# A change to a kernel

A Trainium2 kernel in raw Bass. Each change is traced through the code before it is run; then its result is given, and at the end why.

## The inputs

From the reference program:

~~~python
kernel_name = 'mk_gnn_ffn_d2_gnn_r32_83e154'
~~~

The reference program's inputs, by name, type and shape:

~~~text
x: float32 [3125, 256]
src: int32 [53125]
dst: int32 [53125]
edge_attr_32: float32 [53125, 32]
L0_gnn_Wq: float32 [256, 256]
L0_gnn_bq: float32 [256]
L0_gnn_Wk: float32 [256, 256]
L0_gnn_bk: float32 [256]
L0_gnn_Wv: float32 [256, 256]
L0_gnn_bv: float32 [256]
L0_gnn_Wo: float32 [256, 256]
L0_gnn_bo: float32 [256]
L0_ffn_Wr: float32 [256, 8]
L0_ffn_br: float32 [8]
L0_ffn_ln_g: float32 [8, 256]
L0_ffn_ln_b: float32 [8, 256]
L0_ffn_W1: float32 [8, 256, 1024]
L0_ffn_b1: float32 [8, 1024]
L0_ffn_W2: float32 [8, 1024, 256]
L0_ffn_b2: float32 [8, 256]
L1_gnn_W0: float32 [256, 256]
L1_gnn_a_src0: float32 [4, 64]
L1_gnn_a_dst0: float32 [4, 64]
L1_gnn_b0: float32 [256]
L1_gnn_W1: float32 [256, 256]
L1_gnn_a_src1: float32 [4, 64]
L1_gnn_a_dst1: float32 [4, 64]
L1_gnn_b1: float32 [256]
L1_ffn_sW1: float32 [256, 256]
L1_ffn_sb1: float32 [256]
L1_ffn_sW2: float32 [256, 128]
L1_ffn_sb2: float32 [128]
L1_ffn_sW3: float32 [128, 256]
L1_ffn_sb3: float32 [256]
L1_ffn_eW1: float32 [4, 256, 128]
L1_ffn_eb1: float32 [4, 128]
L1_ffn_eW2: float32 [4, 128, 64]
L1_ffn_eb2: float32 [4, 64]
L1_ffn_eW3: float32 [4, 64, 256]
L1_ffn_eb3: float32 [4, 256]
L1_ffn_gW: float32 [256, 4]
L1_ffn_gb: float32 [4]
~~~

## The kernel

This version passes the check below. Parts that the changes do not touch are left out, as marked.

~~~python
import concourse.bass as bass
from concourse import mybir
from contextlib import ExitStack
import numpy as np
F32, BF16, F16, I32 = mybir.dt.float32, mybir.dt.bfloat16, mybir.dt.float16, mybir.dt.int32
ALU, ACT, AX = mybir.AluOpType, mybir.ActivationFunctionType, mybir.AxisListType
P = 128
N_NODES, N_EDGES = 3125, 53125
NT = -(-N_NODES // P)
NPAD = NT * P
DUMMY = 15 * P
TABLE_ROWS = NPAD + P
# ... lines 13 to 15 left out
EX = ROWE // P
# ... lines 17 to 20 left out
SLOTS = 4
# ... lines 22 to 48 left out
    def sb(self, name, shape, dt=F32):
        return self.stack.enter_context(self.nc.sbuf_tensor(f"{self.name}_{name}", shape, dt))
    def ps(self, name, shape, dt=F32):
        return self.stack.enter_context(self.nc.psum_tensor(f"{self.name}_{name}", shape, dt))
    def sem(self, name):
        self.sems.append(self.nc.alloc_semaphore(name=f"{self.name}_{name}"))
        return self.sems[-1]
# ... lines 56 to 102 left out
        turn = [[m.ps(f"turn{i}{k}", [P, EX, P]) for k in range(3)] for i in range(2)]
# ... lines 104 to 108 left out
        edges_in, cut_done, cast_f, cast_b, valued, turned = (
            [m.sem(f"{x}{i}") for i in range(2)] for x in ("edges_in", "cut_done", "cast_f", "cast_b", "valued", "turned"))
# ... lines 111 to 170 left out
            def _(pe):
                for i in range(2):
                    for k in range(3):
                        if k < 2:
                            pe.wait_ge(cast_f[i], k + 1)
                        else:
                            pe.wait_ge(valued[i], 3)
                        for x in range(EX):
                            last = pe.transpose(turn[i][k][:, x, 0:EROWS], part_f[i][:, k, x * P:(x + 1) * P], c.ident[0:EROWS, 0:EROWS])
                        last.then_inc(turned[i], 1)
def build_neighbour_table(nc, c, g, x_in=None, x_rows=None):
    ROUNDS, PAIRS = g.rounds, g.rounds // TAIL_ROUNDS
    MIN_FULL, MAX_FULL = chunk_limits(ROUNDS)
    XC = EX * CHAINS
    with Mem(nc, f"ix{g.name}") as m:
# ... lines 186 to 300 left out
                def _(pool):
                    pool.memset(start[:, 0, :], 0.0).then_inc(started, 1)
                    pool.wait_ge(counted, 1)
                    for k in range(1, XC):
                        pool.wait_ge(started, k)
                        pool.tensor_tensor(start[:, k, :], start[:, k - 1, :], counts[:, k - 1, :], ALU.add).then_inc(started, 1)
                    pool.wait_ge(maxed, 1)
                    pool.partition_all_reduce(mdeg[:, :], sdeg[:, :], P, RMAX).then_inc(maxed, 1)
                @block.scalar
                def _(act):
                    act.wait_ge(laned, 1)
                    act.activation(fixed[:, :, 1, :], rank_f[:, 0, :].unsqueeze(1).to_broadcast([P, XC, NT]), ACT.Copy).then_inc(lanes_set, 1)
                    act.wait_ge(based, 1)
                    act.activation(fixed[:, :, 0, :], start[:, :, :], ACT.Copy).then_inc(halved, 1)
                    act.wait_ge(lanes_set, 1)
# ... lines 316 to 342 left out
        with Mem(nc, f"ixb{g.name}") as b:
# ... lines 344 to 369 left out
            with nc.Block() as block:
# ... lines 371 to 401 left out
                def _(act):
                    act.wait_ge(run_set, 2)
                    act.sem_inc(earlier_ready, 2)
                    with act.Fori(0, EU) as u:
                        for x in range(EX):
                            s = u * EX + (x + 1)
                            k = x % 2
                            act.activation(snap[:, x, :, :], of_x(run, x).rearrange("p (q t) -> p q t", t=NT), ACT.Copy).then_inc(snapped, 1)
                            act.wait_ge(same_ready, s)
                            act.activation(earlier[:, k, :, :], same[:, k, :, :], ACT.Relu, bias=c.minus1[:, 0:1]).then_inc(earlier_ready, 1)
                @block.vector
                def _(dve):
# ... lines 414 to 455 left out
                    def row(u, uk, i, first):
# ... lines 457 to 473 left out
                def _(pe):
# ... lines 475 to 498 left out
                    def row(u, uk, i, first):
# ... lines 500 to 515 left out
        with Mem(nc, f"ixc{g.name}") as d:
# ... lines 517 to 527 left out
            seq, made, valued, summed, stored = (d.sem(x) for x in ("seq", "made", "valued", "summed", "stored"))
            at_tile = lambda n, r: place[:, :, :, :, :].rearrange("p u x q r -> p (u x q) r")[:, bass.ds(n, 1), r:r + 1].rearrange("p a r -> p (a r)")
            values = g.val_c[:, :, :, :].rearrange("p u x q -> p (u x q)")
            with nc.Block() as block:
# ... lines 532 to 557 left out
                def _(pool):
                    if x_in is not None:
                        pool.wait_ge(row_known, 4)
                        for k in range(NT // GROUP):
# ... lines 562 to 567 left out
                            for t in range(GROUP * k, GROUP * (k + 1)):
                                n = P if t < NT - 1 else N_NODES - (NT - 1) * P
                                pool.indirect_dma_start(out=x_ordered[0:n, first + t % GROUP, :], out_offset=None, in_=x_in,
                                                        in_offset=bass.IndirectOffsetOnAxis(ap=row_i[0:n, t:t + 1], axis=0)).then_inc(x_loaded[k % 2], 16)
# ... lines 572 to 575 left out
                def _(act):
                    wins = act.value_load(g.counts[0:1, 2:3], min_val=1, max_val=MAX_WIN)
                    with act.Fori(0, wins) as w:
                        with act.Fori(0, ETILES // BATCH) as i:
                            for k in range(BATCH):
                                n = w * ETILES + i * BATCH + k
                                act.wait_ge(made, n * 2 + 2)
                                act.activation(oh_p[k % RING][:, :], oh_l[k % RING][:, :], ACT.Copy,
                                               scale=values[:, bass.ds(i * BATCH + k, 1)]).then_inc(valued, 1)
# ... lines 585 to 599 left out
                def _(sp):
                    sp.sem_inc(stored, 16)
                    wins = sp.value_load(g.counts[0:1, 2:3], min_val=1, max_val=MAX_WIN)
                    with sp.Fori(0, wins) as w:
                        sp.wait_ge(g.window_ready, w + 2)
                        sp.sem_inc(g.passed, 1)
                        sp.dma_start(g.neighbours[:, bass.ds(w * WIN, WIN)], table_i[:, :]).then_inc(stored, 16)
                    sp.wait_ge(stored, 16 * wins + 16)
                    sp.sem_inc(g.passed, 1)
D = 256
KC = D // P
GROUP = 5
EPS = 1e-5
def each_tile(eng, body, peel=1):
    with eng.Fori(0, (NT - peel) // 2) as i:
        for s in range(2):
            body(i * 2 + s, s)
    for t in range(NT - peel, NT):
        body(t, t % 2)
def norm_stats(nc, c, name, x, mean, inv):
    with Mem(nc, name) as m:
        stats = m.sb("stats", [P, NT, 6])
        std = m.sb("std", [P, NT])
        stat_done, aggr_done, std_done, inv_done = (m.sem(s) for s in ("stat", "aggr", "std", "inv"))
        with nc.Block() as block:
            @block.vector
            def _(dve):
                for t in range(NT):
                    dve.bn_stats(stats[:, t, :], x[:, t, :]).then_inc(stat_done, 1)
                dve.wait_ge(stat_done, NT)
                for t in range(NT):
                    dve.bn_aggr(mean[:, t, :], stats[:, t, :]).then_inc(aggr_done, 1)
                dve.wait_ge(std_done, 1)
                dve.reciprocal(inv[:, :], std[:, :]).then_inc(inv_done, 1)
                dve.wait_ge(inv_done, 1)
            @block.scalar
            def _(act):
                act.wait_ge(aggr_done, NT)
                act.activation(std[:, :], mean[:, :, 1], ACT.Sqrt, bias=c.eps[:, 0:1]).then_inc(std_done, 1)
def normalise(dve, out, x, mean, inv, t):
    if isinstance(t, int):
        return dve.tensor_scalar(out, x[:, t, :], mean[:, t, 0:1], inv[:, t:t + 1], ALU.subtract, ALU.mult)
    return dve.tensor_scalar(out, x[:, bass.ds(t, 1), :].rearrange("p a f -> p (a f)"),
                             mean[:, bass.ds(t, 1), 0:1].rearrange("p a f -> p (a f)"), inv[:, bass.ds(t, 1)],
                             ALU.subtract, ALU.mult)
def layernorm(nc, c, name, x, out):
    with Mem(nc, name) as m:
        mean, inv = m.sb("mean", [P, NT, 2]), m.sb("inv", [P, NT])
        norm_stats(nc, c, name + "s", x, mean, inv)
        normed = m.sem("normed")
        with nc.Block() as block:
            @block.vector
            def _(dve):
# ... lines 653 to 753 stand in the diff
    av = dh + 1
    v0 = D + h if qk else 0
    act_rounds = 2 if qk else 0
    dve_rounds = ROUNDS - act_rounds
    early = GROUP if qk else NT
    groups = NT // GROUP
    with Mem(nc, name) as m:
        rows = m.sb("rows", [P, SLOTS, ROUNDS, width])
        acc = m.sb("acc", [P, NT, h, av])
# ... lines 763 to 767 left out
        wv = m.sb("wv", [P, SLOTS, ROUNDS + (1 if qk else 0), h, av])
        recip = m.sb("recip", [P, 2, NT, h])
        part = m.ps("part", [P, SLOTS, 512])
        exps = None if qk else m.ps("exps", [P, SLOTS, 64])
        exps_of = lambda k: exps[:, k, 0:(ROUNDS + 1) * h].rearrange("p (r h) -> p r h", h=h)
        prod = m.sb("prod", [P, ROUNDS, D + h]) if qk else m.sb("prod", [P, ROUNDS, h])
        bias_bc = None if qk else m.sb("bias_bc", [P, D])
        idx_in = [m.sem(f"idx_in{k}") for k in range(SLOTS)]
        gathered = [m.sem(f"gathered{k}") for k in range(SLOTS)]
        (own_in, own_rest, chunk_ready, multiplied, summed, maxed, shifted, exped, weighted, act_weighted, peaked, kept, part_sum,
         rescaled, added, state_set, normed, scattered, passed, biased, gelued, bias_in, list_in, list_seen, den) = (
# ... lines 779 to 784 stand in the diff
            tail_cols = eng.value_load(g.counts[0:1, 1:2], min_val=TAIL_ROUNDS, max_val=TAIL_ROUNDS * (PAIRS - 1) * NT)
            full = eng.snap((full + (SLOTS - 1)) // SLOTS)
            return full, eng.snap(full + (tail_cols + (TAIL_ROUNDS * SLOTS - 1)) // (TAIL_ROUNDS * SLOTS))
        with nc.Block(no_gpsimd_drain=True) as block:
            @block.sync
            def _(sp):
# ... lines 791 to 810 left out
                if not qk:
                    sp.dma_start(bias_bc[:, :], bias_row.rearrange("(a n) -> a n", a=1).to_broadcast([P, D])).then_inc(bias_in, 16)
# ... lines 813 to 817 left out
                if begin is not None:
# ... lines 819 to 834 left out
            def _(pool):
                def gather_own(ts, sem):
                    for t in ts:
                        pool.indirect_dma_start(out=own[:, t, :], out_offset=None, in_=own_table,
                                                in_offset=bass.IndirectOffsetOnAxis(ap=g.order[:, t:t + 1], axis=0)).then_inc(sem, 16)
                def gather_block(i, rounds):
                    for k in range(SLOTS):
                        pool.wait_ge(idx_in[k], i * 16 + 16)
                        pool.wait_ge(weighted, i * SLOTS + (k + 1))
# ... lines 844 to 846 left out
                        for r in range(rounds):
                            pool.indirect_dma_start(out=rows[:, k, r * ROUNDS // rounds, :], out_offset=None, in_=table,
                                                    in_offset=bass.IndirectOffsetOnAxis(ap=idx[:, k, r:r + 1], axis=0)).then_inc(gathered[k], 16)
                if own_table is not None:
                    gather_own(range(early), own_in)
                gather_block(0, ROUNDS)
                if own_table is not None:
# ... lines 854 to 858 left out
                    gather_block(i, TAIL_ROUNDS)
                for t in range(NT if out_table is not None else 0):
                    if t % GROUP == 0:
                        pool.wait_ge(normed if qk else gelued, t // GROUP + 1)
                    pool.indirect_dma_start(out=out_table, out_offset=bass.IndirectOffsetOnAxis(ap=g.order[:, t:t + 1], axis=0),
# ... lines 864 to 871 stand in the diff
                if qk:
                    dve.memset(peak[:, :, :], -1.0e30).then_inc(state_set, 1)
                    dve.memset(acc[:, :, :, :], 0.0).then_inc(state_set, 1)
                    dve.wait_ge(state_set, 2)
                    dve.wait_ge(own_in, 16 * early)
                else:
                    if own_table is not None:
                        dve.wait_ge(own_in, 16 * NT)
                    dve.tensor_tensor(recip[:, 0, :, :], own[:, :, HW:HW + h], own[:, :, HW + h:HW + 2 * h], ALU.add).then_inc(state_set, 1)
                    dve.tensor_copy(acc[:, :, :, :].rearrange("p t h f -> p t (h f)"), own[:, :, 0:HW]).then_inc(state_set, 1)
# ... lines 882 to 891 stand in the diff
                def begin_scores(k, n, t, rounds):
                    at = slice(0, ROUNDS, ROUNDS // rounds)
                    row, of_row = rows[:, k, at, :], prod[:, at, :]
                    dve.wait_ge(kept, n)
                    dve.tensor_copy(score[:, k, ROUNDS:ROUNDS + 1, :], peak[:, bass.ds(t, 1), :]).then_inc(peaked, 1)
                    dve.wait_ge(chunk_ready, n)
                    if qk:
                        q = own[:, bass.ds(t, 1), :].to_broadcast([P, rounds, D + h])
                        dve.tensor_tensor(of_row, row[:, :, 0:D + h], q, ALU.mult).then_inc(multiplied, 1)
                    else:
                        dve.tensor_tensor(of_row, row[:, :, HW:HW + h], own[:, bass.ds(t, 1), HW + h:HW + 2 * h].to_broadcast([P, rounds, h]),
                                          ALU.add).then_inc(multiplied, 1)
                def sum_scores(k, n, rounds):
                    at = slice(0, ROUNDS, ROUNDS // rounds)
                    s, of_row = score[:, k, at, :], prod[:, at, :]
                    dve.wait_ge(multiplied, n)
                    if qk:
                        dve.tensor_reduce(s, of_row.rearrange("p r (h d) -> p r h d", d=av), AX.X, ALU.add).then_inc(summed, 1)
# ... lines 910 to 916 left out
                def shift_scores(k, n, t, rounds):
# ... lines 918 to 920 left out
                    dve.tensor_copy(peak[:, bass.ds(t, 1), :], new_peak[:, k, :, :]).then_inc(kept, 1)
                def weight_chunk(k, n, rounds):
                    at = slice(0, dve_rounds, ROUNDS // rounds)
                    dve.wait_ge(exped, n)
                    if not qk:
                        dve.tensor_tensor(wv[:, k, at, :, :], rows[:, k, at, 0:HW].rearrange("p r (h f) -> p r h f", f=av),
                                          exps_of(k)[:, at, :].unsqueeze(3).to_broadcast([P, wv[:, k, at, :, :].shape[1], h, av]), ALU.mult).then_inc(weighted, 1)
                        return
                    row, w = rows[:, k, at, v0:v0 + D], wv[:, k, at, :, :]
                    dve.tensor_tensor(w[:, :, :, 0:dh], row.rearrange("p r (h d) -> p r h d", d=dh),
                                      w[:, :, :, dh:dh + 1].to_broadcast([P, w.shape[1], h, dh]), ALU.mult).then_inc(weighted, 1)
                def rescale(k, n, t):
                    a = acc[:, bass.ds(t, 1), :, :].rearrange("p a h f -> p (a h) f")
                    dve.wait_ge(added, n)
                    factor = wv[:, k, ROUNDS, :, dh:dh + 1] if qk else exps_of(k)[:, ROUNDS, :].unsqueeze(2)
                    dve.tensor_tensor(a, a, factor.to_broadcast([P, h, av]), ALU.mult).then_inc(rescaled, 1)
                def accumulate(k, n, t):
                    a = acc[:, bass.ds(t, 1), :, :].rearrange("p a h f -> p (a h f)")
                    dve.wait_ge(rescaled, n)
                    dve.wait_ge(part_sum, n)
                    dve.tensor_tensor(a, a, part[:, k, 0:h * av], ALU.add).then_inc(added, 1)
# ... lines 942 to 973 left out
                    accumulate(SLOTS - 1 - back, last + (2 - back), t_back)
                dve.wait_ge(added, last + 3)
                dve.tensor_scalar(recip[:, 0, :, :], acc[:, :, :, dh], 1.0e-30, None, ALU.max).then_inc(den, 1)
                dve.wait_ge(den, 1)
                dve.reciprocal(recip[:, 1, :, :], recip[:, 0, :, :]).then_inc(den, 1)
# ... lines 979 to 984 stand in the diff
                                      recip[:, 1, part_t, :].unsqueeze(3).to_broadcast([P, GROUP, h, dh]), ALU.mult).then_inc(normed, 1)
                    if not qk:
# ... lines 987 to 992 stand in the diff
                def weigh_block(i, rounds):
                    step = ROUNDS // rounds
                    for k in range(SLOTS):
                        n = act.snap(i * SLOTS + (k + 1))
                        act.wait_ge(shifted, n)
                        act.activation(wv[:, k, 0:ROUNDS + 1:step, :, dh] if qk else exps_of(k)[:, 0:ROUNDS + 1:step, :], score[:, k, 0:ROUNDS + 1:step, :], ACT.Exp).then_inc(exped, 1)
# ... lines 999 to 1002 left out
                        elif act_rounds:
                            act.wait_ge(exped, n)
                            for r in of_act:
                                for e in range(h):
                                    last = act.activation(wv[:, k, r, e, 0:dh], rows[:, k, r, v0 + e * dh:v0 + (e + 1) * dh], ACT.Copy,
                                                          scale=wv[:, k, r, e, dh:dh + 1])
                            last.then_inc(act_weighted, 1)
                full, blocks = blocks_of(act)
                with act.Fori(0, full) as i:
# ... lines 1012 to 1022 stand in the diff
                def sum_block(i, rounds):
                    for k in range(SLOTS):
                        pe.wait_ge(weighted, i * SLOTS + (k + 1 + SLOTS))
                        if act_rounds:
                            pe.wait_ge(act_weighted, i * SLOTS + (k + 1 + SLOTS))
                        for r in range(0, ROUNDS, ROUNDS // rounds):
                            last = pe.matmul(part[:, k, 0:h * av], c.ident[:, :], wv[:, k, r, :, :].rearrange("p h f -> p (h f)"),
                                             start=(r == 0), stop=(r == ROUNDS - ROUNDS // rounds))
                        last.then_inc(part_sum, 1)
                full, blocks = blocks_of(pe)
                with pe.Fori(0, full) as i:
# ... lines 1034 to 1039 stand in the diff
    t = GROUP * k
    s = t + (1 if t >= DUMMY // P else 0)
    return slice(s, s + GROUP)
NE, HID = 8, 1024
HC = HID // P
A_ROWS = 2 * NPAD
MAX_SLOT_TILES = 57
SLOT_COLS = 60
def top_two(nc, c, name, logits, top, idx_f):
    with Mem(nc, name) as m:
        top8, idx8 = m.sb("top8", [P, NT, 8]), m.sb("idx8", [P, NT, 8], mybir.dt.uint32)
        maxed, found, copied = m.sem("maxed"), m.sem("found"), m.sem("copied")
        with nc.Block() as block:
            @block.vector
            def _(dve):
                for t in range(NT):
                    dve.max(top8[:, t, :], logits[:, t, :]).then_inc(maxed, 1)
                dve.wait_ge(maxed, NT)
                for t in range(NT):
                    dve.max_index(idx8[:, t, :], top8[:, t, :], logits[:, t, :]).then_inc(found, 1)
                dve.wait_ge(found, NT)
                dve.tensor_copy(idx_f[:, :, :], idx8[:, :, 0:2]).then_inc(copied, 1)
                dve.tensor_copy(top[:, :, :], top8[:, :, 0:2]).then_inc(copied, 1)
                dve.wait_ge(copied, 2)
def route(nc, c, r, logits):
    with Mem(nc, "rt") as m:
# ... lines 1066 to 1070 left out
        counts_ps, before_ps = m.ps("counts", [P, 512]), m.ps("before", [P, 512])
# ... lines 1072 to 1083 left out
        chain, ready, expd, summed, made, placed = (m.sem(x) for x in ("chain", "ready", "expd", "summed", "made", "placed"))
        with nc.Block() as block:
            @block.gpsimd
            def _(pool):
                pool.iota(node_f[:, :], pattern=[[P, NT]], base=0, channel_multiplier=1,
                          allow_small_or_imprecise_dtypes=True).then_inc(ready, 1)
            @block.scalar
            def _(act):
                act.wait_ge(ready, 2)
                act.activation(e2[:, :], diff[:, :], ACT.Exp).then_inc(expd, 1)
# ... lines 1094 to 1149 left out
            def _(pe):
                pe.wait_ge(ready, 3)
                flat = chosen[:, 2, :, :].rearrange("p t e -> p (t e)")
                pe.matmul(counts_ps[:, 0:NT * NE], c.ones[:, :], flat, start=True, stop=True)
                pe.matmul(before_ps[:, 0:NT * NE], c.before[:, :], flat, start=True, stop=True).then_inc(summed, 1)
                pe.matmul(slots_ps[:, :], c.zeros[:, 0:P], c.zeros[:, 0:SLOT_COLS], start=True, stop=True).then_inc(placed, 2)
                with pe.Fori(0, NT) as t:
                    for k in range(2):
                        pe.wait_ge(made, t * 4 + 2 * (k + 1))
                        pe.matmul(slots_ps[:, :], oh_lane[:, k, :], oh_tile[:, k, :], start=False, stop=True,
                                  skip_group_check=True).then_inc(placed, 1)
def experts(nc, c, r, xn_rows, y_rows, w):
    with Mem(nc, "ex") as m:
# ... lines 1163 to 1170 left out
        turn, up, down = m.ps("turn", [P, 512]), m.ps("up", [P, HC // 2, 512]), m.ps("down", [P, 2, 512])
        w_in = [m.sem(f"w_in{k}") for k in range(2)]
        (arrived, node_set, turned, scaled, up_done, act_done, down_done, y_ready, y_free, y_stored, bias_in, passed) = (
            m.sem(s) for s in ("arrived", "node_set", "turned", "scaled", "up_done", "act_done", "down_done",
                               "y_ready", "y_free", "y_stored", "bias_in", "passed"))
        def first_tile(eng, e, least=0):
            return eng.value_load(r.first_tile[0:1, bass.ds(e, 1)], min_val=least, max_val=MAX_SLOT_TILES)
        with nc.Block(no_gpsimd_drain=True) as block:
# ... lines 1179 to 1196 left out
            def _(pool):
                total = first_tile(pool, NE, NE)
                def gather(n):
# ... lines 1200 to 1203 left out
                    pool.indirect_dma_start(out=x_in[:, :], out_offset=None, in_=xn_rows,
                                            in_offset=bass.IndirectOffsetOnAxis(ap=node_at[:, :], axis=0)).then_inc(arrived, 16)
                def store(n, first=False):
                    pool.wait_ge(y_ready, n + 3)
                    if not first:
                        pool.wait_ge(y_stored, n * 16)
                    pool.sem_inc(y_free, 1)
                    pool.dma_start(y_rows[bass.ds(n, 1), :, :].rearrange("a p f -> (a p) f"),
                                   y[:, bass.ds(n % 2, 1), :].rearrange("p a f -> p (a f)")).then_inc(y_stored, 16)
# ... lines 1213 to 1243 left out
            def _(pe):
                def turn_tile(n):
                    pe.wait_ge(arrived, n * 16 + 16)
                    for h in range(KC):
                        last = pe.transpose(turn[:, h * P:(h + 1) * P], x_in[:, h * P:(h + 1) * P], c.ident[:, :])
                    last.then_inc(turned, 1)
# ... lines 1250 to 1272 left out
            def _(act):
                total = first_tile(act, NE)
                act.wait_ge(bias_in, 64)
                with act.Fori(0, total) as n:
                    e = act.value_load(r.expert[0:1, bass.ds(n, 1)], min_val=0, max_val=NE - 1)
                    for q in range(HC):
                        if q % 2 == 0:
                            act.wait_ge(up_done, n * (HC // 2) + (q // 2 + 1))
                        act.activation(hid[:, q, :], up[:, q // 2, (q % 2) * P:(q % 2 + 1) * P], ACT.Gelu, bias=b1[:, bass.ds(e, 1), q]).then_inc(act_done, 1)
def combine_and_project(nc, c, r, order, y_rows, x, w_exts, vectors, owns, h_rows):
    n, groups, h_out = len(w_exts), NT // GROUP, owns[0]
# ... lines 1284 to 1287 left out
        rows, a_t = m.sb("rows", [P, GROUP, D]), m.sb("a_t", [P, 2, KC, P])
# ... lines 1289 to 1291 left out
        turn, prod = m.ps("turn", [P, 2, 512]), m.ps("prod", [P, 2, 512])
        arrived = [m.sem(f"arrived{k}") for k in range(groups)]
        (ones_set, w_turned, w_copied, w_mult, extended, added, counted, averaged, rooted, inverted, normed, turned, copied, multiplied, taken, stored) = (
            m.sem(s) for s in ("ones_set", "w_turned", "w_copied", "w_mult", "extended", "added", "counted", "averaged", "rooted", "inverted", "normed",
                               "turned", "copied", "multiplied", "taken", "stored"))
        with nc.Block(no_gpsimd_drain=True) as block:
# ... lines 1298 to 1300 left out
                def scatter(j):
                    for t in range(GROUP * j, GROUP * (j + 1)):
                        pool.wait_ge(taken, 2 * t + 2)
                        pool.indirect_dma_start(out=h_rows, out_offset=bass.IndirectOffsetOnAxis(ap=order[:, t:t + 1], axis=0),
                                                in_=h_out[:, t, :], in_offset=None).then_inc(stored, 16)
# ... lines 1306 to 1378 left out
                def turn_tile(t):
                    pe.wait_ge(normed, t + 1)
                    if t >= 2:
                        pe.wait_ge(copied, t - 1)
                    for h in range(KC):
                        last = pe.transpose(turn[:, t % 2, h * P:(h + 1) * P], rows[:, t % GROUP, h * P:(h + 1) * P], c.ident[:, :])
                    last.then_inc(turned, 1)
                def multiply(t):
                    pe.wait_ge(copied, t + 1)
                    if t >= 2:
                        pe.wait_ge(taken, 2 * t - 2)
                    for h in range(KC):
                        last = pe.matmul(prod[:, t % 2, 0:GW], a_t[:, t % 2, h, :], w_exts[0][:, h, :], start=(h == 0), stop=(h == KC - 1))
                    last.then_inc(multiplied, 1)
# ... lines 1393 to 1399 left out
GH, GC = 4, 64
HW = GH * (GC + 1)
TW = HW + 2 * GH
GW = D + 2 * GH
QH = 8
QW = D + QH
KVW = QW + D
E2, SH2, EH1, EH2 = 4, 128, 128, 64
def finish(nc, c, x, own, gw, gb, w, out, out_row):
    groups, TURNS = NT // GROUP, ((0, 1), (2, 3), (4,))
    UP, DOWN = KC + E2, 1 + E2 // 2
    of = lambda k: slice(GROUP * k, GROUP * (k + 1))
    with Mem(nc, "f") as m:
# ... lines 1413 to 1421 left out
        rows = m.sb("rows", [P, GROUP, D])
# ... lines 1423 to 1433 left out
        turn = m.ps("turn", [P, 512])
# ... lines 1435 to 1443 left out
        with nc.Block(no_gpsimd_drain=True) as block:
# ... lines 1445 to 1556 left out
            def _(act):
# ... lines 1558 to 1576 left out
                for t in range(NT):
                    k, j, s = t // GROUP, t % GROUP, t % 2
                    ahead = k + 1 < groups
                    for q in range(UP):
                        if q % 2 == 0:
                            act.wait_ge(up1, t * (UP // 2) + (q // 2 + 1))
                        act.activation(h1[:, s, q, :], p1[:, q // 2, (q % 2) * P:(q % 2 + 1) * P], ACT.Relu,
                                       bias=bias1[:, q:q + 1]).then_inc(act1, 1)
# ... lines 1585 to 1704 left out
def program(nc, a, out):
    Mem.past.clear()
    dram = lambda name, shape, dt=F32: nc.dram_tensor(name, shape, dt, kind="Internal").ap()
    with Mem(nc, "all") as m:
        c = Names()
        c.lane_f, c.iota_f = m.sb("lane_f", [P, 1]), m.sb("iota_f", [P, WIN])
        c.ident, c.before, c.ones = (m.sb(x, [P, P]) for x in ("ident", "before", "ones"))
# ... lines 1712 to 1728 left out
        h_rows = [dram(f"h_rows{i}", (TABLE_ROWS, TW)) for i in range(2)]
# ... lines 1730 to 1733 left out
        with Mem(nc, "edges") as e:
# ... lines 1735 to 1738 left out
            with Mem(nc, "qkv") as q:
                x_all = q.sb("x_all", [P, NT, D])
                qkv_w, qkv_b = q.sb("w", [P, KC, 3 * D]), q.sb("bias", [P, 3 * D])
                x_loaded, w_ready = [q.sem(f"x_loaded{k}") for k in range(NT // GROUP)], q.sem("w_ready")
                part_b, key_stored = [q.sb(f"part_b{i}", [EROWS, 3, ROWE], BF16) for i in range(2)], q.sem("key_stored")
# ... lines 1744 to 1751 left out
            for g, other in zip(graphs, graphs[::-1]):
                g.val_c = other.value_of
                build_neighbour_table(nc, c, g, *((a.x, x_rows) if g is graphs[1] else ()))
# ... lines 1755 to 1758 left out
        ga = [m.sb(f"ga{i}", [P, KC, GW]) for i in range(2)]
        vectors = [m.sb(f"vectors{i}", [P, KC, 2 * GH]) for i in range(2)]
        with Mem(nc, "first") as first:
            wo, bo = first.sb("wo", [P, KC, D]), first.sb("bo", [P, D])
            row_f = first.sb("row_f", [P, 2, NT])
            weights_in = first.sem("weights_in")
# ... lines 1765 to 1767 left out
            for i, (v, s_src, s_dst) in enumerate(((a.gW0, a.a_src0, a.a_dst0), (a.gW1, a.a_src1, a.a_dst1))):
                loads.append((ga[i][:, :, 0:D], by_half(v)))
                for k, s in enumerate((s_src, s_dst)):
                    for h in range(GH):
                        late.append((vectors[i][(h % 2) * GC:(h % 2 + 1) * GC, h // 2, k * GH + h:k * GH + h + 1],
                                     s[h, :].rearrange("(c o) -> c o", o=1)))
            with Mem(nc, "at") as p:
                own = p.sb("own", [P, NT, QW])
                attend(nc, c, graphs[0], "att", QH, own, q_rows, kv_rows, KVW, att_rows, True, begin=(loads, late, vectors, weights_in))
            xn_rows = dram("xn_rows", (NPAD, D))
            add_and_norm(nc, c, att_rows, graphs[1].order, row_f, out_row, wo, bo, wr, br, weights_in, 16 * (len(loads) + len(late)), x, logits, xn_rows)
# ... lines 1779 to 1781 left out
        route(nc, c, r, logits)
        w = Names()
        w.w1, w.w2, w.b1, w.b2, w.ln_g, w.ln_b = a.W1, a.W2, a.b1, a.b2, a.ln_g, a.ln_b
        experts(nc, c, r, xn_rows, y_rows, w)
        g = graphs[1]
# ... lines 1787 to 1800 stand in the diff
    groups = NT // GROUP
    of = lambda k: slice(GROUP * k, GROUP * (k + 1))
    hd, half = D // QH, 3 * D // 2
    q_scale = float(hd ** -0.5)
    with Mem(nc, "qk") as m:
# ... lines 1806 to 1808 left out
        rows, a_t = m.sb("rows", [P, 2 * GROUP, D]), m.sb("a_t", [P, 2, KC, P])
        turn, prod = m.ps("turn", [P, 2, 512]), m.ps("prod", [P, 2, 2, 512])
        fill = {}
        for _, width, low in fills:
            if (width, str(low)) not in fill:
                fill[width, str(low)] = m.sb(f"fill{len(fill)}", [P, width]), low
        n_low = sum(low is not None for _, low in fill.values())
        (cleared, lowered, filled, counted, averaged, rooted, inverted, normed, turned, copied, multiplied, taken, stored) = (
            m.sem(s) for s in ("cleared", "lowered", "filled", "counted", "averaged", "rooted", "inverted", "normed", "turned", "copied",
                               "multiplied", "taken", "stored"))
        def heads(rows):
            return rows.rearrange("p t (h d) -> p t h d", d=hd + 1)
        def by_head(cols):
            return cols.rearrange("p (h d) -> p h d", d=hd)
        with nc.Block() as block:
            @block.sync
            def _(sp):
                sp.wait_ge(lowered, n_low)
                for table, width, low in fills:
                    sp.dma_start(table, fill[width, str(low)][0][:, :]).then_inc(filled, 16)
                for k in range(groups):
                    sp.wait_ge(taken, GROUP * (k + 1))
                    sp.dma_start(tiles(q_rows, QW)[:, table_tiles(k), :], q_all[:, of(k), :]).then_inc(stored, 16)
                    sp.dma_start(tiles(kv_rows, KVW)[:, table_tiles(k), :], kv_all[:, of(k), :]).then_inc(stored, 16)
                sp.wait_ge(filled, 16 * len(fills))
                sp.wait_ge(key_stored, 32)
                sp.wait_ge(stored, 32 * groups)
            @block.vector
            def _(dve):
# ... lines 1838 to 1845 left out
                def norm_tile(t):
                    dve.wait_ge(inverted, t // GROUP + 1)
                    if t >= 2 * GROUP:
                        dve.wait_ge(turned, t - 2 * GROUP + 1)
# ... lines 1850 to 1910 left out
            def _(pe):
                def turn_tile(t):
                    pe.wait_ge(normed, t + 1)
                    if t >= 2:
                        pe.wait_ge(copied, t - 1)
                    for h in range(KC):
                        last = pe.transpose(turn[:, t % 2, h * P:(h + 1) * P], rows[:, t % (2 * GROUP), h * P:(h + 1) * P], c.ident[:, :])
                    last.then_inc(turned, 1)
# ... lines 1919 to 1932 left out
def add_and_norm(nc, c, att_rows, order, row_f, out_row, wo, bo, wr, br, weights_in, all_weights, x, logits, xn_rows):
    groups = NT // GROUP
# ... lines 1935 to 1937 left out
    with Mem(nc, "an") as m:
        att, xt, xn = (m.sb(s, [P, NT, D]) for s in ("att", "xt", "xn"))
        a_t = m.sb("a_t", [P, 2, KC, P])
# ... lines 1941 to 1943 left out
        turn = m.ps("turn", [P, 2, 512])
        prod = m.ps("prod", [P, GROUP, 512])
        scores = m.ps("scores", [P, 512])
        loaded = [m.sem(f"loaded{k}") for k in range(groups)]
        row_known, biased, turned, copied, used, added, scored, stored = (
            m.sem(s) for s in ("row_known", "biased", "turned", "copied", "used", "added", "scored", "stored"))
        counted, averaged, rooted, inverted, normed = ([m.sem(f"{s}{i}") for i in range(2)] for s in ("counted", "averaged", "rooted", "inverted", "normed"))
        with nc.Block(no_gpsimd_drain=True) as block:
            @block.sync
            def _(sp):
                for k in range(groups):
                    sp.wait_ge(normed[1], GROUP * (k + 1))
                    sp.dma_start(xn_rows[GROUP * k * P:GROUP * (k + 1) * P, :].rearrange("(t p) f -> p t f", p=P), xn[:, of(k), :]).then_inc(stored, 16)
                sp.wait_ge(stored, 16 * groups)
            @block.gpsimd
            def _(pool):
                for t in range(NT):
                    pool.indirect_dma_start(out=att[:, t, :], out_offset=None, in_=att_rows,
                                            in_offset=bass.IndirectOffsetOnAxis(ap=order[:, t:t + 1], axis=0)).then_inc(loaded[t // GROUP], 16)
            @block.tensor
            def _(pe):
                def turn_tile(rows, n):
                    if n >= 2:
                        pe.wait_ge(copied, n - 1)
                    for h in range(KC):
                        last = pe.transpose(turn[:, n % 2, h * P:(h + 1) * P], rows[:, h * P:(h + 1) * P], c.ident[:, :])
                    last.then_inc(turned, 1)
# ... lines 1971 to 2108 left out
~~~

## The check

Each version is built for the chip and then run in the instruction-level simulator with its race detector on. The run must end, and the outputs must be finite and agree with the reference within bounds. A version can fail by a data race, a semaphore race, a deadlock, NaN or inf, wrong values, a read of memory that it has not written, or a refusal by the build. The simulator fills memory that was never written with NaN and refuses most reads of bytes that still belong to an earlier tile.

## Change 1, to the kernel above

~~~diff
--- before.py
+++ after.py
@@ -653,101 +653,7 @@
                 for t in range(NT):
                     normalise(dve, out[:, t, :], x, mean, inv, t).then_inc(normed, 1)
                 dve.wait_ge(normed, NT)
-def project(nc, c, name, weights, bias, n_out, banks, a=None, norm=None, take_dve=None, store=None, n_stores=0, load=None,
-            scatter=None):
-    with Mem(nc, name) as m:
-        rows = m.sb("rows", [P, 2, D])
-        a_t = m.sb("a_t", [P, 2, KC, P])
-        turn = m.ps("turn", [P, 2, 512])
-        prod = m.ps("prod", [P, 2, banks, 512])
-        per = n_out // banks
-        loaded = [m.sem(f"loaded{k}") for k in range(NT // GROUP)]
-        tiles_in, staged, turned, copied, multiplied, taken, stored = (
-            m.sem(s) for s in ("tiles_in", "staged", "turned", "copied", "mult", "taken", "stored"))
-        scattered = m.sem("scattered")
-        def stage(eng, t, s):
-            eng.wait_ge(turned, t + 1)
-            if norm is not None:
-                normalise(eng, rows[:, s, :], *norm, t).then_inc(staged, 1)
-                return
-            if load is not None:
-                eng.wait_ge(tiles_in, t + 1)
-            eng.activation(rows[:, s, :], a[:, bass.ds(t, 1), :].rearrange("p a f -> p (a f)"), ACT.Copy).then_inc(staged, 1)
-        with nc.Block(no_gpsimd_drain=True) as block:
-            @block.sync
-            def _(sp):
-                if load is not None:
-                    for k in range(NT // GROUP):
-                        load(sp, k).then_inc(loaded[k], 16)
-                    for k in range(NT // GROUP):
-                        sp.wait_ge(loaded[k], 16)
-                        sp.sem_inc(tiles_in, GROUP)
-                if store is not None:
-                    for k in range(NT // GROUP):
-                        sp.wait_ge(taken, GROUP * (k + 1) + 2)
-                        for ins in store(sp, k):
-                            ins.then_inc(stored, 16)
-                    sp.wait_ge(stored, 16 * (NT // GROUP) * n_stores)
-            @block.gpsimd
-            def _(pool):
-                if scatter is not None:
-                    for t in range(NT):
-                        pool.wait_ge(taken, t + 3)
-                        scatter(pool, t).then_inc(scattered, 16)
-                    pool.wait_ge(scattered, 16 * NT)
-            @block.tensor
-            def _(pe):
-                pe.sem_inc(multiplied, 2)
-                pe.sem_inc(turned, 2)
-                def turn_tile(t, s):
-                    pe.wait_ge(staged, t + 1)
-                    pe.wait_ge(copied, t + 1)
-                    for h in range(KC):
-                        last = pe.transpose(turn[:, s, h * P:(h + 1) * P], rows[:, s, h * P:(h + 1) * P], c.ident[:, :])
-                    last.then_inc(turned, 1)
-                def multiply(t, s):
-                    pe.wait_ge(copied, t + 3)
-                    pe.wait_ge(taken, t + 1)
-                    for b in range(banks):
-                        out = prod[:, s, b, 0:per]
-                        for h in range(KC):
-                            last = pe.matmul(out, a_t[:, s, h, :], weights[:, h, b * per:(b + 1) * per],
-                                             start=(h == 0), stop=(bias is None and h == KC - 1))
-                        if bias is not None:
-                            last = pe.matmul(out, c.ones[0:1, :], bias[0:1, b * per:(b + 1) * per], start=False, stop=True)
-                    last.then_inc(multiplied, 1)
-                def tile(t, s):
-                    if not (isinstance(t, int) and t == NT - 1):
-                        turn_tile(t + 1, 1 - s)
-                    multiply(t, s)
-                turn_tile(0, 0)
-                each_tile(pe, tile)
-            @block.scalar
-            def _(act):
-                act.sem_inc(copied, 2)
-                def tile(t, s):
-                    act.wait_ge(turned, t + 3)
-                    act.wait_ge(multiplied, t + 1)
-                    act.activation(a_t[:, s, :, :].rearrange("p h n -> p (h n)"), turn[:, s, 0:D], ACT.Copy).then_inc(copied, 1)
-                    if norm is None and not (isinstance(t, int) and t + 2 >= NT):
-                        stage(act, t + 2, s)
-                if norm is None:
-                    for t in range(2):
-                        stage(act, t, t)
-                each_tile(act, tile, peel=3)
-            @block.vector
-            def _(dve):
-                dve.sem_inc(taken, 2)
-                def tile(t, s):
-                    if norm is not None and not (isinstance(t, int) and t + 2 >= NT):
-                        stage(dve, t + 2, s)
-                    dve.wait_ge(multiplied, t + 3)
-                    take_dve(dve, t, prod[:, s, :, :]).then_inc(taken, 1)
-                if norm is not None:
-                    for t in range(2):
-                        stage(dve, t, t)
-                each_tile(dve, tile, peel=3)
-def attend(nc, c, g, name, heads, own, own_table, table, width, out_table, qk, bias_row=None, begin=None):
+def attend(nc, c, g, name, heads, own, own_table, table, width, out_table, qk, bias_row=None, begin=None, onward=None):
     ROUNDS, PAIRS = g.rounds, g.rounds // TAIL_ROUNDS
     MIN_FULL, MAX_FULL = chunk_limits(ROUNDS)
     h, dh = heads, D // heads
@@ -779,6 +685,10 @@
             m.sem(s) for s in ("own_in", "own_rest", "chunk_ready", "multiplied", "summed", "maxed", "shifted",
                                "exped", "weighted", "act_weighted", "peaked", "kept", "part_sum", "rescaled", "added", "state_set",
                                "normed", "scattered", "passed", "biased", "gelued", "bias_in", "list_in", "list_seen", "den"))
+        if onward is not None:
+            next_w, next_own, next_rows = onward
+            a_t = m.sb("a_t", [P, 2, KC, P])
+            turned, copied, multiplied, taken, sent = (m.sem(s) for s in ("turned", "copied", "mult", "taken", "sent"))
         vectors_cleared = m.sem("vectors_cleared") if begin is not None else None
         def blocks_of(eng):
             full = eng.value_load(g.counts[0:1, 0:1], min_val=MIN_FULL, max_val=MAX_FULL)
@@ -864,8 +774,18 @@
                                             in_=own[:, t, 0:D], in_offset=None).then_inc(scattered, 16)
                 if out_table is not None:
                     pool.wait_ge(scattered, 16 * NT)
+                if onward is not None:
+                    for t in range(NT):
+                        pool.wait_ge(taken, t + 1)
+                        pool.indirect_dma_start(out=next_rows, out_offset=bass.IndirectOffsetOnAxis(ap=g.order[:, t:t + 1], axis=0),
+                                                in_=next_own[:, t, :], in_offset=None).then_inc(sent, 16)
+                    pool.wait_ge(sent, 16 * NT)
             @block.vector
             def _(dve):
+                dve.sem_inc(weighted, SLOTS)
+                dve.sem_inc(added, 3)
+                dve.sem_inc(rescaled, 2)
+                dve.sem_inc(kept, 1)
                 if begin is not None:
                     for buf in begin[2]:
                         dve.memset(buf[:, :, :], 0.0).then_inc(vectors_cleared, 1)
@@ -882,10 +802,6 @@
                     dve.wait_ge(state_set, 2)
                     dve.scalar_tensor_tensor(peak[:, :, :], recip[:, 0, :, :], 0.2, recip[:, 0, :, :], ALU.mult, ALU.max).then_inc(state_set, 1)
                     dve.wait_ge(state_set, 3)
-                dve.sem_inc(weighted, SLOTS)
-                dve.sem_inc(added, 3)
-                dve.sem_inc(rescaled, 2)
-                dve.sem_inc(kept, 1)
                 full, blocks = blocks_of(dve)
                 def tile_at(at):
                     return dve.value_load(listed[0:1, bass.ds(at, 1), 0], min_val=0, max_val=NT - 1)
@@ -979,6 +895,12 @@
                 dve.wait_ge(den, 2)
                 if not qk:
                     dve.wait_ge(bias_in, 16)
+                def take_group(k):
+                    for t in range(GROUP * k, GROUP * (k + 1)):
+                        prod_t = part[:, 2 + t % 2, 0:GW]
+                        dve.wait_ge(multiplied, t + 1)
+                        dve.tensor_copy(next_own[:, t, 0:HW].rearrange("p (h f) -> p h f", f=av)[:, :, 0:dh], prod_t[:, 0:D].rearrange("p (h f) -> p h f", f=dh))
+                        dve.tensor_copy(next_own[:, t, HW:TW], prod_t[:, D:GW]).then_inc(taken, 1)
                 for k in range(groups):
                     part_t = slice(GROUP * k, GROUP * (k + 1))
                     dve.tensor_tensor(own[:, part_t, 0:D].rearrange("p t (h d) -> p t h d", d=dh), acc[:, part_t, :, 0:dh],
@@ -987,6 +909,10 @@
                         dve.wait_ge(normed, k + 1)
                         dve.tensor_tensor(own[:, part_t, 0:D], own[:, part_t, 0:D], bias_bc[:, :].unsqueeze(1).to_broadcast([P, GROUP, D]),
                                           ALU.add).then_inc(biased, 1)
+                    if onward is not None and k > 0:
+                        take_group(k - 1)
+                if onward is not None:
+                    take_group(groups - 1)
             @block.scalar
             def _(act):
                 act.sem_inc(act_weighted, SLOTS)
@@ -1012,11 +938,21 @@
                     weigh_block(i, ROUNDS)
                 with act.Fori(full, blocks) as i:
                     weigh_block(i, TAIL_ROUNDS)
+                def copy_group(k):
+                    for t in range(GROUP * k, GROUP * (k + 1)):
+                        act.wait_ge(turned, t + 1)
+                        if t >= 2:
+                            act.wait_ge(multiplied, t - 1)
+                        act.activation(a_t[:, t % 2, :, :].rearrange("p h n -> p (h n)"), part[:, t % 2, 0:D], ACT.Copy).then_inc(copied, 1)
                 if not qk:
                     for k in range(groups):
                         act.wait_ge(biased, k + 1)
                         out = own[:, GROUP * k:GROUP * (k + 1), 0:D]
                         act.activation(out, out, ACT.Gelu).then_inc(gelued, 1)
+                        if onward is not None and k > 0:
+                            copy_group(k - 1)
+                    if onward is not None:
+                        copy_group(groups - 1)
             @block.tensor
             def _(pe):
                 pe.sem_inc(part_sum, 2)
@@ -1034,6 +970,26 @@
                     sum_block(i, ROUNDS)
                 with pe.Fori(full, blocks) as i:
                     sum_block(i, TAIL_ROUNDS)
+                def turn_tile(t):
+                    pe.wait_ge(gelued, t // GROUP + 1)
+                    if t >= 2:
+                        pe.wait_ge(copied, t - 1)
+                    for f in range(KC):
+                        last = pe.transpose(part[:, t % 2, f * P:(f + 1) * P], own[:, t, f * P:(f + 1) * P], c.ident[:, :])
+                    last.then_inc(turned, 1)
+                def multiply(t):
+                    pe.wait_ge(copied, t + 1)
+                    if t >= 2:
+                        pe.wait_ge(taken, t - 1)
+                    for f in range(KC):
+                        last = pe.matmul(part[:, 2 + t % 2, 0:GW], a_t[:, t % 2, f, :], next_w[:, f, :], start=(f == 0), stop=(f == KC - 1))
+                    last.then_inc(multiplied, 1)
+                if onward is not None:
+                    turn_tile(0)
+                    for t in range(NT):
+                        if t + 1 < NT:
+                            turn_tile(t + 1)
+                        multiply(t)
 def tiles(table, w):
     return table.rearrange("(t p) w -> p t w", p=P)
 def table_tiles(k):
@@ -1787,14 +1743,7 @@
         with Mem(nc, "gat") as p:
             own = [p.sb(f"own{i}", [P, NT, TW]) for i in range(2)]
             combine_and_project(nc, c, r, g.order, y_rows.rearrange("t p f -> (t p) f"), x, ga, vectors, own, h_rows[0])
-            attend(nc, c, g, "gt0", GH, own[0], None, h_rows[0], TW, None, False, bias_row=a.gb0)
-            def take_dve(dve, t, prod):
-                row = own[1][:, bass.ds(t, 1), :].rearrange("p a f -> p (a f)")
-                dve.tensor_copy(row[:, 0:HW].rearrange("p (h f) -> p h f", f=GC + 1)[:, :, 0:GC], prod[:, 0, 0:D].rearrange("p (h f) -> p h f", f=GC))
-                return dve.tensor_copy(row[:, HW:TW], prod[:, 0, D:GW])
-            project(nc, c, "gap1", ga[1], None, GW, 1, a=own[0][:, :, 0:D], take_dve=take_dve,
-                    scatter=lambda pool, t: pool.indirect_dma_start(
-                        out=h_rows[1], out_offset=bass.IndirectOffsetOnAxis(ap=g.order[:, t:t + 1], axis=0), in_=own[1][:, t, :], in_offset=None))
+            attend(nc, c, g, "gt0", GH, own[0], None, h_rows[0], TW, None, False, bias_row=a.gb0, onward=(ga[1], own[1], h_rows[1]))
             attend(nc, c, g, "gt1", GH, own[1], None, h_rows[1], TW, None, False, bias_row=a.gb1)
             finish(nc, c, x, own[1], gw, gb, a, out, out_row)
 def project_qkv(nc, c, wt, bias, w_ready, x, x_loaded, key_stored, q_rows, kv_rows, fills):
~~~

### Trace

1. The hunks in order.
   - Hunk 1 removes `project` (own `turn`, `prod`, `rows`, `a_t`, semaphores) and gives `attend` the parameter `onward=None`.
   - Hunk 2, when `onward` is set, unpacks `next_w, next_own, next_rows`, makes `a_t` [P, 2, KC, P] and five semaphores bound to `turned, copied, multiplied, taken, sent`.
   - Hunk 3 adds 25 pool scatters of `next_own` to `next_rows` on `taken` and `sent`, and moves four DVE `sem_inc` lines (`weighted`, `added`, `rescaled`, `kept`) to the start of the vector stream.
   - Hunk 4 deletes those four from their old place.
   - Hunks 5 and 6 add `take_group` on DVE, reading `part` slots 2 and 3 and writing `next_own`.
   - Hunk 7 adds `copy_group` on ACT, from `part` slots 0 and 1 to `a_t`.
   - Hunk 8 adds PE `turn_tile` (into slots 0 and 1) and `multiply` (into slots 2 and 3).
   - Hunk 9 drops the `project` call and passes `onward=(ga[1], own[1], h_rows[1])` for "gt0".

2. Moved increments. `pool.wait_ge(weighted, i * SLOTS + (k + 1))` at i = 0 needs 1 to 4, met by `sem_inc(weighted, SLOTS)`. Earlier credit lets the first gathers into `rows` start sooner; they still wait for `idx_in[k]`, and DVE's reads wait for `chunk_ready`. PE asks for `k + 1 + SLOTS`, at least 5, so it still needs a real weighting. `kept`, `added` and `rescaled` have their printed waits on DVE itself, after the `state_set` waits. Nothing printed depends on the old place.

3. Shapes and operands. `part` is [P, 4, 512] fp32, so each slot is one 2 KiB bank. A product of GW = 264 columns fits one. Transposes fill 256 columns. DVE copies 4 heads of 64 columns into a stride of 65, then TW - HW = 8 columns from D to GW = 264, which is 8. Each copy has a single PSUM input and an SBUF output. The matmul takes `a_t` [P, 128] and `next_w` [P, 264], both SBUF. All legal. The ones column of `own[1]` was not written by the old `take_dve` either; its writer lies in omitted lines of `combine_and_project`, which receives both `own` tensors.

4. Is `part` free when PE begins turning? `turn_tile(0)` waits `gelued` 1, which follows `biased` 1, then `normed` 1, then `den` 2, then `dve.wait_ge(added, last + 3)`. Every `accumulate` read of `part` is therefore finished. Closed.

5. PE and ACT over slots 0 and 1. `turn_tile(2)` waits `copied` 1, so tile 0 has left slot 0. `copy_group` at t = 2 waits `turned` 3 and `multiplied` 1, intended to mean that tile 0's matmul has released `a_t` slot 0. `multiply(2)` waits `copied` 3 and `taken` 1. As counts from zero these agree.

6. Could the streams deadlock at a group edge? PE reaches `turn_tile(5)` before `multiply(4)`; it needs `gelued` 2. ACT at k = 1 performs that GELU before `copy_group(0)`, and DVE issues `biased` 2 before `take_group(0)`. At k = 4 the pattern repeats: `turn_tile(20)` needs `gelued` 5, issued before `copy_group(3)`. No cycle.

7. Does each semaphore really start from zero at this stage? The five new names must be tested against names already bound in `attend`. The existing tuple reads `(own_in, own_rest, chunk_ready, multiplied, summed, maxed, ...`. So `multiplied` is already the score semaphore. The new line `turned, copied, multiplied, taken, sent = (...)` rebinds that same local to the semaphore "mult".

8. Who now increments "mult"? `begin_scores` is a closure in the same function and looks the name up when called, which is after the rebinding. Its non-qk branch ends `ALU.add).then_inc(multiplied, 1)`, once for every chunk. `sum_scores` has `dve.wait_ge(multiplied, n)`, on the same object. The scoring loop is consistent with itself, so nothing stops there. But at its end "mult" already holds one count per chunk. The edge list has 53125 edges over 128 lanes, at least 416 rounds of gathering, and the scoring is in blocks of SLOTS = 4 chunks. The exact count rests on omitted lines, yet it is at least 1 after any trip.

9. Replay of the tail with that base, say C chunks. DVE at k = 1 issues the bias add with `biased` 2, then `take_group(0)`, t = 0: `dve.wait_ge(multiplied, 1)`. C is at least 1, so the wait passes on DVE's own old increments. DVE then reads `part[:, 2, 0:256]` with `tensor_copy`. PE's `multiply(0)` writes that bank after `turn_tile(0)`, `turn_tile(1)` and `copied` 1. ACT gives `copied` 1 only in `copy_group(0)`, after its GELU of group 1, which itself waits for `biased` 2. DVE's read comes directly after that add, and PE's write comes later, with no edge between them.

10. Does any other edge order the two? `multiply(0)` has no `taken` wait, since that needs t >= 2. `multiply(2)` waits `taken` 1, which orders the read of tile 0 before the write of tile 2 only. From PE to DVE the sole link is "mult", now useless for t < C. So the read and the matmul write of slot 2 are unordered. The Trainium skill's PSUM page says the hardware does not arbitrate two engines on one bank and quadrant, so the conflict is real there too.

11. The same loss on ACT: at t = 2 `act.wait_ge(multiplied, 1)` passes at once, so rewriting `a_t` slot 0 may meet `multiply(0)` still reading it. That is a second unordered pair.

12. Values: slot 2 holds old chunk sums, already written and finite, so `next_own` would take stale numbers and the scatter would send them to `h_rows[1]`. That is a later consequence. Is it a semaphore race instead? PE's increments come after all scoring increments through `gelued`, so the count order is fixed, and the t + 1 threshold is always met by DVE's own increments. The access itself is what lacks an order.

13. Weighing. The handshake design, shapes and moved credits hold, but the name `multiplied` is shared by two protocols. The certain fault is DVE reading `part` slots 2 and 3 unordered with PE's matmuls, followed by ACT over `a_t`; wrong values would come behind it. The forecast is a report of a data race on the PSUM tile `part`, with a semaphore report as the less likely alternative.

Verdict before the run: it fails with a data race (chance of passing: 3 in 100).

### Result

The version read memory that it had not written, or went out of bounds.

~~~text
RuntimeError: Attempt to read data for psum tensor gt0_part (id: 37) accessed memory that's potentially conflicting with
  - att_part (line 52, 
~~~

## Trying a fix

Steps 7 to 9 found it: `multiplied` is rebound. The premature DVE copy reads `gt0_part` up to GW = 264, while the chunk sums wrote only h * av = 260 columns; the rest still belongs to `att_part`, allocated at line 52. The message is cut there.

~~~diff
--- before.py
+++ after.py
@@ -689,5 +689,5 @@
             next_w, next_own, next_rows = onward
             a_t = m.sb("a_t", [P, 2, KC, P])
-            turned, copied, multiplied, taken, sent = (m.sem(s) for s in ("turned", "copied", "mult", "taken", "sent"))
+            turned, copied, mult, taken, sent = (m.sem(s) for s in ("turned", "copied", "mult", "taken", "sent"))
         vectors_cleared = m.sem("vectors_cleared") if begin is not None else None
         def blocks_of(eng):
@@ -899,5 +899,5 @@
                     for t in range(GROUP * k, GROUP * (k + 1)):
                         prod_t = part[:, 2 + t % 2, 0:GW]
-                        dve.wait_ge(multiplied, t + 1)
+                        dve.wait_ge(mult, t + 1)
                         dve.tensor_copy(next_own[:, t, 0:HW].rearrange("p (h f) -> p h f", f=av)[:, :, 0:dh], prod_t[:, 0:D].rearrange("p (h f) -> p h f", f=dh))
                         dve.tensor_copy(next_own[:, t, HW:TW], prod_t[:, D:GW]).then_inc(taken, 1)
@@ -943,5 +943,5 @@
                         act.wait_ge(turned, t + 1)
                         if t >= 2:
-                            act.wait_ge(multiplied, t - 1)
+                            act.wait_ge(mult, t - 1)
                         act.activation(a_t[:, t % 2, :, :].rearrange("p h n -> p (h n)"), part[:, t % 2, 0:D], ACT.Copy).then_inc(copied, 1)
                 if not qk:
@@ -984,5 +984,5 @@
                     for f in range(KC):
                         last = pe.matmul(part[:, 2 + t % 2, 0:GW], a_t[:, t % 2, f, :], next_w[:, f, :], start=(f == 0), stop=(f == KC - 1))
-                    last.then_inc(multiplied, 1)
+                    last.then_inc(mult, 1)
                 if onward is not None:
                     turn_tile(0)
~~~

With its own name, "mult" counts only the PE's 25 products, so DVE reads each bank after all 264 columns are written, and ACT rewrites `a_t` only after its matmul. The scoring keeps its original semaphore. No space or semaphore is added. The group-edge order has no cycle once counts start from zero; what remains is a hidden fault in left-out lines, which seems unlikely. Chance of passing: 91 in 100.

The patched version passed the check.

The run confirms the four renamed lines together; the build and simulator took them, and the patched version was not run on a chip. The patch cures the fault: "mult" now counts only matmuls. It gives up no overlap intended by the change. No run tested the wait in `copy_group` alone. Renaming the score semaphore in the older tuple, `begin_scores` and `sum_scores` would likely also do, subject to left-out lines.

## Why change 1 failed

The check decides the case: it refuses most reads of bytes that still belong to an earlier tile, and this one among them. The reader is likely the second copy, `prod_t[:, D:GW]`, since the first stays within columns that gt0's sums wrote. Before the change, `project` had its own scope, its own `multiplied` and its own `prod`. On a chip, by the code, DVE would copy old sums into `next_own`, and those go to `next_rows`.

The trace in hindsight. Steps 7 to 9 reached the cause; step 12 went wrong. It says "slot 2 holds old chunk sums, already written and finite", assuming the sums cover every column read. Step 3 had GW = 264, but the trace never set it against `part[:, k, 0:h * av]`. The uncovered columns turn an early read into a refused one, met when the read executes, so step 13 ranked the race too high.

Step 11 is also false for the chip. `act.wait_ge(turned, t + 1)` at t = 2 needs `turn_tile(2)`, issued after `multiply(0)`. The Trainium skill's TensorE page says matmuls complete in program order, and a transpose is a matmul, so `a_t` slot 0 is already released. Step 13 repeats the false claim in "followed by ACT over `a_t`". No run tests that order alone for this pair. The patched version also waits on `mult` there. Its DVE read waits for the matmul, so the unordered pair of step 10 is gone.

To carry over. When a change adds semaphores inside a function whose closures look names up at call time, check each new name against those already bound. If a wait is thereby void, compare the columns of the early read with those the current tile has written, before choosing between a race and a refused read.
